# A change to a kernel

A Trainium2 kernel in raw Bass. Each change is traced through the code before it is run; then its result is given, and at the end why.

## The inputs

The reference program's inputs, by name, type and shape:

~~~text
L0_attn_x: float32 [1, 2048, 128]
L0_attn_Wq: float32 [128, 128]
L0_attn_bq: float32 [128]
L0_attn_Wk: float32 [128, 128]
L0_attn_bk: float32 [128]
L0_attn_Wv: float32 [128, 128]
L0_attn_bv: float32 [128]
L0_attn_q_conv: float32 [128, 4]
L0_attn_k_conv: float32 [128, 4]
L0_attn_v_conv: float32 [128, 4]
L0_attn_Wa: float32 [128, 16]
L0_attn_ba: float32 [16]
L0_attn_Wb: float32 [128, 16]
L0_attn_bb: float32 [16]
L0_attn_Wg: float32 [128, 128]
L0_attn_bg: float32 [128]
L0_attn_gn_scale: float32 [128]
L0_attn_gn_bias: float32 [128]
L0_attn_Wo: float32 [128, 128]
L0_attn_bo: float32 [128]
L0_ffn_Wr1: float32 [128, 64]
L0_ffn_br1: float32 [64]
L0_ffn_ln_scale: float32 [64]
L0_ffn_ln_bias: float32 [64]
L0_ffn_Wr2: float32 [64, 8]
L0_ffn_br2: float32 [8]
L0_ffn_W1: float32 [8, 128, 1024]
L0_ffn_b1: float32 [8, 1024]
L0_ffn_W2: float32 [8, 512, 128]
L0_ffn_b2: float32 [8, 128]
L1_attn_ln1_scale: float32 [128]
L1_attn_ln1_bias: float32 [128]
L1_attn_Wq: float32 [128, 16, 8]
L1_attn_bq: float32 [16, 8]
L1_attn_Wk: float32 [128, 16, 8]
L1_attn_bk: float32 [16, 8]
L1_attn_Wv: float32 [128, 16, 8]
L1_attn_bv: float32 [16, 8]
L1_attn_Wo: float32 [16, 8, 128]
L1_attn_bo: float32 [128]
L1_attn_ln2_scale: float32 [128]
L1_attn_ln2_bias: float32 [128]
L1_attn_W1: float32 [128, 512]
L1_attn_b1: float32 [512]
L1_attn_W2: float32 [512, 128]
L1_attn_b2: float32 [128]
L1_ffn_Win: float32 [128, 64]
L1_ffn_bin_: float32 [64]
L1_ffn_W1: float32 [64, 16]
L1_ffn_b1: float32 [64, 16]
L1_ffn_W2: float32 [64, 16]
L1_ffn_b2: float32 [64]
L1_ffn_Wout: float32 [64, 128]
L1_ffn_bout: float32 [128]
L2_attn_wq: float32 [128, 128]
L2_attn_wk: float32 [128, 128]
L2_attn_wv: float32 [128, 128]
L2_attn_wgq: float32 [128, 64]
L2_attn_wgk: float32 [128, 64]
L2_attn_wgv: float32 [128, 64]
L2_attn_r_out_w: float32 [64, 128]
L2_attn_gate_local_w: float32 [16, 8]
L2_attn_gate_remote_w: float32 [16, 8]
L2_attn_w_out: float32 [128, 128]
L2_ffn_W_r: float32 [128, 128]
L2_ffn_W_k: float32 [128, 128]
L2_ffn_W_v: float32 [128, 128]
L2_ffn_mu_r: float32 [128]
L2_ffn_mu_k: float32 [128]
L3_attn_Wq: float32 [128, 1024]
L3_attn_Wkv: float32 [128, 2048]
L3_attn_Wo: float32 [1024, 128]
L3_attn_bo: float32 [128]
L3_ffn_attn_nw: float32 [128]
L3_ffn_attn_nb: float32 [128]
L3_ffn_wg: float32 [128, 8]
L3_ffn_inter_w: float32 [8, 128, 512]
L3_ffn_inter_b: float32 [8, 512]
L3_ffn_output_w: float32 [8, 512, 128]
L3_ffn_output_b: float32 [8, 128]
L3_ffn_res_inter_w: float32 [128, 512]
L3_ffn_res_inter_b: float32 [512]
L3_ffn_res_output_w: float32 [512, 128]
L3_ffn_res_output_b: float32 [128]
L3_ffn_res_coef: float32 [128, 2]
~~~

## The kernel

This version passes the check below. Parts that the changes do not touch are left out, as marked.

~~~python
import math
from contextlib import ExitStack, contextmanager
import concourse.bass as bass
from concourse import mybir
F32 = mybir.dt.float32
ALU = mybir.AluOpType
ACT = mybir.ActivationFunctionType
AX = mybir.AxisListType
ds = bass.ds
P = 128
TOK = 2048
CH = 512
NCH = TOK // CH
NT = TOK // P
HEADS, HD = 16, 8
# ... lines 16 to 23 left out
def cs(c):
    return slice(c * CH, (c + 1) * CH)
@contextmanager
def stage(nc, *signals):
    sems = [nc.alloc_semaphore(f"{name}_{nc.next_id()}") for name in signals]
    with nc.Block() as block:
        yield (block, *sems)
    nc.clear_and_free_semaphores(sems)
    nc.all_engine_barrier()
# ... lines 33 to 45 left out
    at, n = {}, 0
# ... lines 47 to 49 left out
        at[name] = n
        n += rows
    return at, -(-n // P)
def constants(nc, m, inp, alloc, x_dram):
    at, tiles = row_of_vectors()
    m.at = at
# ... lines 56 to 66 left out
    with ExitStack() as own:
        rows = own.enter_context(sbuf(nc, "vector_rows", [P, tiles, P]))
        turned = own.enter_context(psum(nc, "vectors_turned", [P, tiles, CH]))
        with stage(nc, "rows_zeroed", "ones_set", "shaped", "rows_loaded", "vectors_turned", "cols_ready",
# ... lines 71 to 102 left out
            def load(eng, names):
                for name in names:
                    tile, r = divmod(at[name], P)
                    src = inp[name]
                    if len(src.shape) == 2:
                        src = src.rearrange("a b -> (a b)")
# ... lines 109 to 140 left out
        ps = own.enter_context(psum(nc, "x_turned", [P, NCH, CH]))
# ... lines 142 to 155 left out
        ps = own.enter_context(psum(nc, "y_turned", [P, NCH, CH]))
# ... lines 157 to 177 left out
def layernorm(nc, m, src, dst, eps, width=P, scale=None, bias=None, after=None, loads=()):
# ... lines 179 to 247 left out
SEG = 32
NSEG = TOK // SEG
PAIRS = SEG // 2
# ... lines 251 to 254 left out
    sb = lambda name, shape: own.enter_context(sbuf(nc, name, shape))
# ... lines 256 to 272 left out
        sb = lambda name, shape: own.enter_context(sbuf(nc, name, shape))
# ... lines 274 to 442 left out
        sb = lambda name, shape: own.enter_context(sbuf(nc, name, shape))
# ... lines 444 to 447 left out
        ps = own.enter_context(psum(nc, "proj", [P, 2, 4, CH]))
# ... lines 449 to 589 left out
def l0_recur(nc, m, r, w1, w2):
    with ExitStack() as own:
        sb = lambda name, shape: own.enter_context(sbuf(nc, name, shape))
# ... lines 593 to 601 left out
        half = lambda x: x[:].rearrange("p t k j -> p (t k j)").rearrange("p (j f) -> p j f", f=P)
# ... lines 603 to 613 left out
        with stage(nc, "z_set", "qa_ready", "bd_ready", "us_ready", "os_ready", "zs_ready", "zks_ready", "az_ready",
# ... lines 615 to 692 left out
            def _(pe):
# ... lines 694 to 700 left out
                def part(n):
# ... lines 702 to 796 left out
            def _(act):
# ... lines 798 to 802 left out
                def part(n):
# ... lines 804 to 849 left out
                def state_blocks(g):
# ... lines 851 to 856 left out
                    for h in range(HEADS):
                        act.activation(Sb[:, g % 2, :, h * HD:(h + 1) * HD], T[:, js(g), :], ACT.Copy,
                                       scale=m.head_ones[:, h * HD:h * HD + 1]).then_inc(s_blocks, 1)
# ... lines 860 to 944 left out
        sb = lambda name, shape: own.enter_context(sbuf(nc, name, shape))
# ... lines 946 to 949 left out
        ps = own.enter_context(psum(nc, "group_sums", [P, CH]))
# ... lines 951 to 997 left out
        sb = lambda name, shape: own.enter_context(sbuf(nc, name, shape))
# ... lines 999 to 1016 left out
def layer0(nc, m, inp):
    with ExitStack() as own:
        sb = lambda name, shape: own.enter_context(sbuf(nc, name, shape))
# ... lines 1020 to 1027 left out
        r.expert_rows = nc.dram_tensor(f"slots_out_{nc.next_id()}", [TILES * TILE, P], F32, kind="Internal").ap()
# ... lines 1029 to 1040 left out
ST = CAP // P
SLOTS = EXPERTS * CAP
DROPPED = float(2 * SLOTS)
def layer3_moe(nc, m, inp, r):
    with ExitStack() as own:
        sb = lambda name, shape: own.enter_context(sbuf(nc, name, shape))
        w1, w2 = sb("w_up3", [P, EXPERTS, FF]), sb("w_down3", [P, EXPERTS, FT, P])
        b2 = sb("b_down3", [P, EXPERTS, P])
        disp = nc.dram_tensor(f"dispatched_{nc.next_id()}", [SLOTS, P], F32, kind="Internal").ap()
        r.expert_rows = nc.dram_tensor(f"expert_rows_{nc.next_id()}", [SLOTS, P], F32, kind="Internal").ap()
# ... lines 1051 to 1058 left out
        sb = lambda name, shape: own.enter_context(sbuf(nc, name, shape))
# ... lines 1060 to 1222 left out
def moe_experts(nc, m, r, disp, w1, w2, b2, loaded, scattered):
    with ExitStack() as own:
        sb = lambda name, shape: own.enter_context(sbuf(nc, name, shape))
# ... lines 1226 to 1232 left out
        with stage(nc, "rows0", "rows1", "rows2", "rows3", "turned", "features", "up", "hidden", "down", "biased") as (
# ... lines 1234 to 1236 left out
            def _(sp):
                sp.wait_ge(scattered, 16 * NT)
                src = disp.rearrange("(n p) f -> p n f", p=P)
                for c in range(NCH):
                    sp.dma_start(slots[:, 4 * c:4 * c + 4, :], src[:, 4 * c:4 * c + 4, :]).then_inc(rows[c], 16)
                dst = r.expert_rows.rearrange("(e s p) f -> p e s f", s=ST, p=P)
                for e in range(EXPERTS):
                    sp.wait_ge(biased, e + 1)
                    sp.dma_start(dst[:, e, :, :], out[:, e, :, :]).then_inc(r.stored, 16)
                sp.wait_ge(r.stored, 16 * EXPERTS)
            @block.tensor
            def _(pe):
# ... lines 1249 to 1255 left out
                def down_of(e):
                    if e >= 2:
                        pe.wait_ge(biased, e - 1)
# ... lines 1259 to 1297 left out
def bias_out(dve, e, down, biased, dps, b2, out):
    dve.wait_ge(down, e + 1)
    dve.tensor_tensor(out[:, e, :, :], dps[:, e % 2, 0:CAP].rearrange("p (s f) -> p s f", f=P),
                      b2[:, e, :].unsqueeze(1).to_broadcast([P, ST, P]), ALU.add).then_inc(biased, 1)
def hidden_mlp_and_units(nc, m, w, src, base):
    FIRST = 3
    with ExitStack() as own:
        sb = lambda name, shape: own.enter_context(sbuf(nc, name, shape))
# ... lines 1306 to 1309 left out
        with stage(nc, "cleared", "up", "hidden", "down", "based", "added", "units_in", "units_ready", "relued", "summed",
# ... lines 1311 to 1313 left out
            def _(pe):
# ... lines 1315 to 1320 left out
                for c in range(NCH):
                    for f in range(FT):
                        if c:
                            pe.wait_ge(hidden, (c - 1) * FT + f + 1)
                        pe.matmul(ups[:, f, :], w.up[:, f * P:(f + 1) * P], src[:, cs(c)], start=True, stop=True).then_inc(up, 1)
# ... lines 1326 to 1383 left out
def layer1_attention(nc, m, inp):
    KEPS = 1e-3
    with ExitStack() as own:
        sb = lambda name, shape: own.enter_context(sbuf(nc, name, shape))
        y, q, xres = sb("l1_y", [P, TOK]), sb("phi_q", [P, TOK]), sb("x_res", [P, TOK])
        wq, wkv, wo, bkv = sb("w_q", [P, P]), sb("w_kv", [P, 2 * P]), sb("w_o", [P, P]), sb("b_kv", [1, 2 * P])
# ... lines 1390 to 1400 left out
        with ExitStack() as inner:
# ... lines 1402 to 1404 left out
            with stage(nc, "kv_tokens", "q_logits", "kv_raw", "k_ready", "v_ready", "kv_sum", "ones_set", "blocks", "q_ready",
# ... lines 1406 to 1409 left out
                def _(pe):
# ... lines 1411 to 1427 left out
                    for c in range(NCH):
                        pe.matmul(qps[:, c, :], wq[:], y[:, cs(c)], start=True, stop=True).then_inc(q_logits, 1)
# ... lines 1430 to 1456 left out
        with ExitStack() as inner:
# ... lines 1458 to 1460 left out
            with stage(nc, "num_ready", "den_ready", "logged", "inverted", "attn_ready", "projected", "res_ready", "res_biased") as (
                    block, num_ready, den_ready, logged, inverted, attn_ready, projected, res_ready, res_biased):
                @block.tensor
                def _(pe):
                    def project(c):
                        pe.wait_ge(attn_ready, c + 1)
                        if c >= 2:
                            pe.wait_ge(res_ready, c - 1)
                        pe.matmul(ops[:, c % 2, :], wo[:], q[:, cs(c)], start=True, stop=True).then_inc(projected, 1)
# ... lines 1470 to 1478 left out
                def _(act):
                    act.preload_act_table_set(LN_EXP)
                    for c in range(NCH):
# ... lines 1482 to 1484 left out
                        act.activation(inv[:, c, :], inv[:, c, :], ACT.Exp, scale=-1.0).then_inc(inverted, 1)
                @block.vector
                def _(dve):
                    def residual(c):
                        dve.wait_ge(projected, c + 1)
                        dve.scalar_tensor_tensor(out=xres[:, cs(c)], in0=ops[:, c % 2, :], scalar=m.col("L1_attn_bo"),
                                                 in1=m.xn[:, cs(c)], op0=ALU.add, op1=ALU.add).then_inc(res_ready, 1)
# ... lines 1492 to 1501 left out
        w.inp, w.out = sb("w_in", [P, 2, 2, w.U]), sb("w_out", [P, 2, P])
        w.w1, w.b1, w.w2 = sb("unit_w1", [P, w.INNER]), sb("unit_b1", [P, w.INNER]), sb("unit_w2", [P, w.INNER])
        w.ends = sb("unit_biases", [P, 2])
        half = lambda h: slice(h * w.U, (h + 1) * w.U)
# ... lines 1506 to 1514 left out
def layer2_ffn(nc, m, inp):
    with ExitStack() as own:
        sb = lambda name, shape: own.enter_context(sbuf(nc, name, shape))
# ... lines 1518 to 1524 left out
        ps = own.enter_context(psum(nc, "rk", [P, 4, CH]))
        vps = own.enter_context(psum(nc, "v", [P, 2, CH]))
        mus = ("L2_ffn_mu_r", "L2_ffn_mu_k")
        with stage(nc, "w_turned", "w_ready", "om_ready", "zeroed", "prev_ready", "first", "mixed", "r_logits", "k_logits",
# ... lines 1529 to 1558 left out
            def _(pool):
                pool.memset(prev[:, 0:1], 0.0).then_inc(zeroed, 1)
                pool.tensor_copy(prev[:, 1:TOK], m.xn[:, 0:TOK - 1]).then_inc(prev_ready, 1)
# ... lines 1562 to 1583 left out
WIN = 32
LAT, LH = 64, 8
NEG = -1e30
def l2_window(nc, m, inp, r):
# ... lines 1588 to 1590 left out
    with ExitStack() as own:
        sb = lambda name, shape: own.enter_context(sbuf(nc, name, shape))
# ... lines 1593 to 1596 left out
        wv = sb("w_v", [P, P])
# ... lines 1598 to 1608 left out
        with stage(nc, "padded", "k_cut", "masks_set", "v_zeroed", "q_masked", "x_copied", "v_raw", "scored",
# ... lines 1610 to 1624 left out
            def at(t, s, off):
                return t[:, s * KW + off:s * KW + off + KW] if isinstance(s, int) else t[:, ds(s * KW + off, KW)]
            G8 = [P, 8, KW]
            @block.gpsimd
            def _(pool):
                pool.memset(vm[:], 0.0).then_inc(v_zeroed, 1)
                pool.memset(xpad[:, 0:WIN], 0.0).then_inc(padded, 1)
                pool.tensor_copy(xpad[:, WIN:], m.xn[:]).then_inc(padded, 1)
# ... lines 1633 to 1635 left out
                for q in range(4):
                    part = mask[q * WIN:(q + 1) * WIN, :]
# ... lines 1638 to 1640 left out
                for q in range(4):
                    part = mask[q * WIN:(q + 1) * WIN, :]
# ... lines 1643 to 1649 left out
                def prepare(s, par):
                    if not before(s, 2):
                        pool.wait_ge(scored, s - 1)
                        pool.wait_ge(v_raw, s - 1)
# ... lines 1654 to 1672 left out
            def _(pe):
                pe.wait_ge(k_cut, 4)
                pe.wait_ge(padded, 3)
                def front(s, par):
# ... lines 1677 to 1684 left out
                    mm.then_inc(v_raw, 1)
# ... lines 1686 to 1690 left out
                    mm.then_inc(scored, 1)
# ... lines 1692 to 1716 left out
            def _(act):
                def exp(s, k):
                    act.wait_ge(less_max, s + 1)
                    act.activation(x[:, k], x[:, k], ACT.Exp).then_inc(exped, 1)
                def values(s, k):
                    if not before(s, 4):
                        act.wait_ge(out_raw, s - 3)
                    act.wait_ge(v_raw, s + 1)
                    for i in range(2):
                        rows = slice(64 * i, 64 * i + 64)
                        act.activation(vm[rows, k, :].rearrange("p (q n w e) -> p q n w e", q=2, w=4, e=HD)[:, :, 0:8, i, :],
                                       vps[rows, k % 2, 0:2 * P].rearrange("p (n q w e) -> p q n w e", q=2, w=2, e=HD)[:, :, :, i, :],
                                       ACT.Copy).then_inc(v_masked, 1)
                def pick(s, par):
                    act.wait_ge(out_raw, s + 1)
                    for a in range(4):
                        rows = slice(WIN * a, WIN * a + WIN)
                        act.activation(at(r.local, s, 0)[rows].rearrange("p (b i) -> p b i", b=2),
                                       ops[rows, par, 0:2 * P].rearrange("p (b a i) -> p b a i", b=2, a=4)[:, :, a, :],
                                       ACT.Copy).then_inc(local_ready, 1)
# ... lines 1737 to 1740 left out
                def body(s, k):
# ... lines 1742 to 1747 left out
                    act.activation(pt[:, par].rearrange("p a n -> p (a n)"), tps[:, par, :], ACT.Copy).then_inc(pt_ready, 1)
# ... lines 1749 to 1755 left out
            def _(dve):
# ... lines 1757 to 1759 left out
                def front(s, k):
# ... lines 1761 to 1763 left out
                    dve.wait_ge(scored, s + 1)
# ... lines 1765 to 1777 left out
                def middle(s, k):
                    dve.wait_ge(exped, s + 1)
# ... lines 1780 to 1792 left out
def l2_latent(nc, m, inp, r):
# ... lines 1794 to 1796 left out
    with ExitStack() as own:
        sb = lambda name, shape: own.enter_context(sbuf(nc, name, shape))
# ... lines 1799 to 1815 left out
        with stage(nc, "mask_set", "pooled", "kv_raw", "blocks", "q_raw", "q_ready", "scored", "shifted", "maxed",
# ... lines 1817 to 1836 left out
            def _(pool):
                pool.memset(lmask[:], 0.0).then_inc(mask_set, 1)
                pool.wait_ge(mask_set, 1)
                for q in range(4):
                    part = lmask[q * 32:(q + 1) * 32]
# ... lines 1842 to 1849 left out
            def _(pe):
# ... lines 1851 to 1855 left out
                def project(n):
                    if not before(n, 1):
                        pe.wait_ge(q_ready, n)
                    pe.matmul(qps[:, 0:P], wg[:, 0:2, :].rearrange("p a n -> p (a n)"), tile(m.xn, n), start=True, stop=True).then_inc(q_raw, 1)
                def score(n, par):
# ... lines 1861 to 1863 left out
                    pe.matmul(sps[:, par, :], gq[:, par, :], gk[:].rearrange("p h n -> p (h n)"), start=True, stop=True)\
                      .then_inc(scored, 1)
# ... lines 1866 to 1889 left out
            def _(act):
                def copy_q(n, par):
                    act.wait_ge(q_raw, n + 1)
                    if not before(n, 2):
                        act.wait_ge(scored, n - 1)
                    act.activation(gq[:, par, :], qps[:, 0:P], ACT.Copy).then_inc(q_ready, 1)
                def exp(n, k):
                    act.wait_ge(less_max, n + 1)
                    act.activation(x[:, k], x[:, k], ACT.Exp).then_inc(exped, 1)
                def body(n, k):
# ... lines 1900 to 1907 left out
                    act.activation(pt[:, par].rearrange("p a n -> p (a n)"), tps[:, par, :], ACT.Copy).then_inc(pt_ready, 1)
# ... lines 1909 to 1914 left out
            def _(dve):
                CHUNK = TOK // NL
                dve.tensor_reduce(pm[:], m.xn[:].rearrange("p (n c) -> p n c", c=CHUNK), AX.X, ALU.add).then_inc(pooled, 1)
# ... lines 1918 to 1936 left out
                def front(n, k):
# ... lines 1938 to 1941 left out
                    dve.wait_ge(scored, n + 1)
# ... lines 1943 to 1947 left out
                def middle(n, k):
                    dve.wait_ge(exped, n + 1)
# ... lines 1950 to 1968 left out
def layer2_attention(nc, m, inp):
    with ExitStack() as own:
        sb = lambda name, shape: own.enter_context(sbuf(nc, name, shape))
# ... lines 1972 to 1978 left out
        with ExitStack() as inner:
            r.k = inner.enter_context(sbuf(nc, "l2_k", [P, TOK]))
            with psum(nc, "qk_proj", [P, 2, NCH, CH]) as ps, stage(nc, "q_raw", "k_raw", "q_ready", "k_ready", "gates") as (
                    block, q_raw, k_raw, q_ready, k_ready, gates):
                @block.tensor
                def _(pe):
                    for c in range(NCH):
                        pe.matmul(ps[:, 0, c, :], w[:, 0, :], m.xn[:, cs(c)], start=True, stop=True).then_inc(q_raw, 1)
                        pe.matmul(ps[:, 1, c, :], w[:, 1, :], m.xn[:, cs(c)], start=True, stop=True).then_inc(k_raw, 1)
                @block.scalar
                def _(act):
                    for c in range(NCH):
                        act.wait_ge(q_raw, c + 1)
                        act.activation(r.q[:, cs(c)], ps[:, 0, c, :], ACT.Copy).then_inc(q_ready, 1)
                @block.vector
                def _(dve):
                    for i, name in enumerate(("L2_attn_gate_local_w", "L2_attn_gate_remote_w")):
                        dve.tensor_scalar(gate_w[:, i, :], m.head_ones[:], m.col(name), None, ALU.mult).then_inc(gates, 1)
                    for c in range(NCH):
                        dve.wait_ge(k_raw, c + 1)
# ... lines 1999 to 2005 left out
        with stage(nc, "logits", "gated", "rem_raw", "local_scaled", "rem_scaled", "mixed", "projected", "added") as (
                block, logits, gated, rem_raw, local_scaled, rem_scaled, mixed, projected, added):
            @block.tensor
            def _(pe):
                def project(c):
                    pe.wait_ge(mixed, c + 1)
                    if c >= 2:
                        pe.wait_ge(added, c - 1)
                    pe.matmul(ops[:, c % 2, :], w[:, 2, :], r.local[:, cs(c)], start=True, stop=True).then_inc(projected, 1)
                for c in range(NCH):
# ... lines 2016 to 2021 left out
                    if c:
                        project(c - 1)
                project(NCH - 1)
# ... lines 2025 to 2049 left out
F16 = mybir.dt.float16
def weave(a, b, early=0.0):
    out, i = [], 0
    for j, y in enumerate(b):
# ... lines 2054 to 2058 left out
def layer3_attention(nc, m, inp, r):
    H, DH = 16, 64
    SCALE, EPS = DH ** -0.5, 1e-8
    LIFT = 2.0 ** 14
    VW = 2 * DH + 1
    PAIRS = NT // 2
# ... lines 2065 to 2074 stand in the diff
    for p in range(2, NT + 2):
        for half in (1, 0):
            slot_of[p, half] = len(slots)
            slots.append((p, half))
    assert len(slots) % RING == 0
    for p in range(2):
        for half in (1, 0):
            slot_of[p, half] = slot_of[NT + p, half] - len(slots)
    def banks(p, half):
        s = slot_of[p, half] % RING
        return slice(2 * s, 2 * s + 2)
    exps_of = lambda p: (1, 0) if ORDER[p] >= NT // 2 else (0,)
# ... lines 2087 to 2089 left out
    def place(p):
        t = ORDER[p]
        return p // 2 % 2, (0 if p % 2 == 0 else ORDER[p - 1] + 1), t + 1
    held_by = lambda p: (p - 4, p - 3) if p in (0, 2) else (p - 4,)
    def wait(eng, sem, value):
        if not isinstance(value, int) or value > 0:
            eng.wait_ge(sem, value)
    def heads(eng, prologue, head, epilogue):
        prologue(lambda per_head, k, ahead=0: per_head * (ahead - 1) + k)
        def pair(i, first, last):
            for par in range(2):
                head(lambda per_head, k, ahead=0: i * (2 * per_head) + (par + ahead) * per_head + k,
                     par, i, first and par == 0, last and par == 1)
        for i in range(H // 2):
            pair(i, i == 0, i == H // 2 - 1)
        epilogue(lambda per_head, k, ahead=0: H * per_head + ahead * per_head + k)
    def heads_in_line(prologue, head, epilogue):
        prologue(lambda per_head, k, ahead=0: per_head * (ahead - 1) + k)
        for h in range(H):
            head(lambda per_head, k, ahead=0: (h + ahead) * per_head + k, h % 2, h, h == 0, h == H - 1)
        epilogue(lambda per_head, k, ahead=0: H * per_head + ahead * per_head + k)
    def shift(at, par, p, n=NT):
        d = p // n
        return (lambda per_head, k, ahead=0: at(per_head, k, ahead + d)), (par if d == 0 else 1 - par), p % n
    with ExitStack() as own:
        sb = lambda name, shape, dt=F32: own.enter_context(nc.sbuf_tensor(f"{name}_{nc.next_id()}", shape, dt))
# ... lines 2116 to 2124 stand in the diff
            pTh, pTl = sb("pT_high", [P, 2, BLOCKS, P], F16), sb("pT_low", [P, 2, BLOCKS, P], F16)
            tri = sb("past", [P, P])
            mx, bias = sb("half_max", [P, 2, 2]), sb("exp_bias", [P, NT])
            raw = sb("o_raw", [P, 2, NT, VW])
            den = sb("den", [P, 2, 2, NT])
# ... lines 2130 to 2140 stand in the diff
                turns_by = lambda p: 16 * (p // 4 + 1)
                PER_SLOT = NT // 4
                def turned_before(eng, turned, at, p):
                    for before in held_by(p):
                        now, _, b = shift(at, 0, before)
                        wait(eng, turned[b % 4], now(16 * PER_SLOT, turns_by(b)))
# ... lines 2147 to 2155 stand in the diff
                        wait(sp, summed, at(PAIRS, p // 2 + 1 - 2))
                        sp.dma_start_transpose(pTh[:, buf, b0:b0 + n, :], flat(ph[:, buf, b0:b0 + n, :]))\
                          .then_inc(high_turned[p % 4], 16)
                    def turn_low(at, p):
                        buf, b0, n = place(p)
                        wait(sp, p_low, at(NT, p + 1))
                        sp.dma_start_transpose(pTl[:, buf, b0:b0 + n, :], flat(pl[:, buf, b0:b0 + n, :]))\
                          .then_inc(low_turned[p % 4], 16)
                    def prologue(at):
                        sp.dma_start(wv[:], inp["L3_attn_Wkv"][:, ds(H * DH, H * DH)]).then_inc(wv_loaded, 16)
                        load(0)
                        load(1)
                    def head(at, par, h, first, last):
                        for p in range(NT):
                            if not first or p >= 1:
# ... lines 2171 to 2177 stand in the diff
                    heads_in_line(prologue, head, epilogue)
                @block.gpsimd
                def _(pool):
                    def finish(at, par, pair, piece):
                        n = slice(piece * NT // 2, (piece + 1) * NT // 2)
                        if piece == 0:
                            wait(pool, o_out, at(PAIRS, PAIRS))
                        part = lambda a: raw[:, par, n, a:a + DH]
                        pool.tensor_tensor(part(0), part(0), part(DH), ALU.add).then_inc(o_summed, 1)
                        wait(pool, o_summed, at(2, piece + 1))
                        wait(pool, den_inverted, at(1, 1))
                        pool.tensor_tensor(o_all[:, ds(pair, 1), n, par, :], part(0).unsqueeze(1),
                                           den[:, par, 1, n].unsqueeze(1).unsqueeze(3).to_broadcast([P, 1, NT // 2, DH]), ALU.mult)\
                            .then_inc(o_ready, 1)
                    def mask(at, p):
                        buf, b0, n = place(p)
                        wait(pool, exped, at(NEXP, exps_before(p + 1)))
                        diag = p32[:, buf, b0 + n - 1, :]
                        pool.tensor_tensor(diag, diag, tri[:], ALU.mult).then_inc(masked, 1)
                    def low(at, p):
                        buf, b0, n = place(p)
                        wait(pool, p_high, at(NT, p + 1))
                        turned_before(pool, low_turned, at, p)
                        pool.tensor_tensor(flat(pl[:, buf, b0:b0 + n, :]), flat(p32[:, buf, b0:b0 + n, :]),
                                           flat(ph[:, buf, b0:b0 + n, :]), ALU.subtract).then_inc(p_low, 1)
                    def prologue(at):
# ... lines 2204 to 2208 left out
                        pool.memset(tri[:], 1.0).then_inc(const_set, 1)
                        pool.memset(v2[:, :, :, 2 * DH:VW + 1], 1.0).then_inc(const_set, 1)
                        pool.wait_ge(const_set, 2)
                        pool.affine_select(out=tri[:], in_=tri[:], compare_op=ALU.is_ge, fill=0.0, base=0,
                                           pattern=[[-1, P]], channel_multiplier=1).then_inc(const_set, 1)
                        pool.wait_ge(const_set, 3)
                    def head(at, par, i, first, last):
                        for p in range(NT):
                            mask(at, p)
                            if not first or p >= 1:
                                low(*shift(at, par, p - 1)[::2])
# ... lines 2220 to 2222 left out
                    def epilogue(at):
                        low(*shift(at, 0, -1)[::2])
                        for piece in range(2):
                            finish(shift(at, 0, -1)[0], 1, H // 2 - 1, piece)
                    heads(pool, prologue, head, epilogue)
                @block.tensor
                def _(pe):
                    def free(at, p, half, first):
# ... lines 2231 to 2236 left out
                                slot, ahead = slot + len(slots), ahead - 1
                        p, half = slots[slot]
                        if first and ahead and p < NT:
                            return
                        now, _, p = shift(at, 0, p)
                        wait(pe, half_maxed, now(2 * NT, 2 * p + 2 - half, ahead))
# ... lines 2243 to 2257 stand in the diff
                    def scores(at, par, p, half):
# ... lines 2259 to 2272 stand in the diff
                    def add_up(at, par, pair, piece, pieces):
                        work = products(pair)
                        mine = work[piece * len(work) // pieces:(piece + 1) * len(work) // pieces]
                        for p, part, b in mine:
                            buf, b0, n = place(p)
                            if b == 0:
                                wait(pe, (high_turned, low_turned)[part][p % 4], at(16 * PER_SLOT, turns_by(p)))
                            if (p, part, b) == work[0]:
                                wait(pe, o_out, at(PAIRS, pair))
                                if pair == 0:
                                    wait(pe, const_set, 3)
                                    wait(pe, v_copied, at(4, 4))
                            mm = pe.matmul(o_pair[:, p % 2, 0:VW], (pTh, pTl)[part][:, buf, b0 + b, :], v2[:, par, b, 0:VW],
                                           start=(part == 0 and b == 0), stop=(part == 1 and b == n - 1))
                        if piece == pieces - 1:
                            mm.then_inc(summed, 1)
                    def head(at, par, i, first, last):
                        for s in range(PAIRS):
                            for i in range(2):
                                for half in (1, 0):
# ... lines 2293 to 2301 stand in the diff
                    def prologue(at):
                        pe.wait_ge(wv_loaded, 16)
                        for u in range(2 * NT):
                            if u >= 8:
                                pe.wait_ge(v_low, u - 7)
                            values(u // 2, u % 2, u % 8)
# ... lines 2308 to 2314 stand in the diff
                                    free(shift(at, 0, NT)[0], p, half, False)
                                scores(at, 1, NT + p, half)
                    def epilogue(at):
                        for pair in range(-LAG, 0):
                            now, v_par, k = shift(at, 0, pair, PAIRS)
                            add_up(now, v_par, k, 0, 1)
                    heads(pe, prologue, head, epilogue)
# ... lines 2322 to 2334 stand in the diff
                                       ACT.Copy).then_inc(v_high, 1)
                    def exp(at, p):
                        buf, b0, n = place(p)
                        wait(act, biased, at(NT, p + 1))
                        wait(act, p_low, at(NT, held_by(p)[-1] + 1))
                        for half in exps_of(p):
                            first, w = 8 * half, min(n - 8 * half, 8)
                            act.activation(flat(p32[:, buf, b0 + first:b0 + first + w, :]),
                                           flat(ps[:, banks(p, half), :])[:, 0:w * P], ACT.Exp,
                                           bias=bias[:, p:p + 1]).then_inc(exped, 1)
                    def copy_v(par, pair, piece):
                        n = slice(piece * NT // 4, (piece + 1) * NT // 4)
                        act.activation(v2[:, par, n, 0:2 * DH], v_all[:, pair, n, par, :] if isinstance(pair, int) else
                                       o_all[:, ds(pair, 1), n, par, :].bitcast(F16).rearrange("p o n d -> p (o n) d"), ACT.Copy)\
                           .then_inc(v_copied, 1)
                    def split(at, p):
                        buf, b0, n = place(p)
                        wait(act, masked, at(NT, p + 1))
                        turned_before(act, high_turned, at, p)
                        act.activation(flat(ph[:, buf, b0:b0 + n, :]), flat(p32[:, buf, b0:b0 + n, :]), ACT.Copy)\
                           .then_inc(p_high, 1)
                    def out(at, par, pair):
                        wait(act, summed, at(PAIRS, pair + 1))
                        if pair == 0:
                            wait(act, o_ready, at(2, -2))
                        act.activation(raw[:, par, 2 * pair:2 * pair + 2, :], o_pair[:, :, 0:VW], ACT.Copy).then_inc(o_out, 1)
                    def head(at, par, h, first, last):
                        for s in range(PAIRS):
                            exp(at, 2 * s)
                            if LAG < s <= LAG + 4 and not last:
                                if s == LAG + 1:
                                    wait(act, summed, at(PAIRS, 0))
                                copy_v(1 - par, h + par, s - LAG - 1)
                            if not first or s > LAG:
                                out(*shift(at, par, s - LAG - 1, PAIRS))
                            for i in range(2):
                                if i:
# ... lines 2372 to 2379 stand in the diff
                        for u in range(len(UNITS)):
                            high(at, 0, u, u % 8)
                        act.wait_ge(v_low, 2 * NT)
                        act.wait_ge(const_set, 2)
                        for piece in range(4):
                            copy_v(0, 0, piece)
                    def epilogue(at):
                        split(*shift(at, 0, -1)[::2])
                        for pair in range(-LAG - 1, 0):
                            out(*shift(at, 0, pair, PAIRS))
                    heads(act, prologue, head, epilogue)
# ... lines 2391 to 2406 stand in the diff
                                          v_all[:, 4 * g:4 * g + 4, n, :, 0:DH], ALU.subtract).then_inc(v_low, 1)
                    def maxima(at, p):
                        b = [banks(p, half) for half in range(2)]
                        now, _, p = shift(at, 0, p)
                        for half in (1, 0):
                            wait(dve, scored, now(2 * NT, 2 * p + 2 - half))
                            dve.tensor_reduce(mx[:, p % 2, half:half + 1], flat(ps[:, b[half], :]), AX.X, ALU.max, negate=True)\
                               .then_inc(half_maxed, 1)
                        wait(dve, half_maxed, now(2 * NT, 2 * p + 2))
                        wait(dve, exped, now(NEXP, exps_before(p + 1), -1))
                        dve.tensor_scalar(bias[:, p:p + 1], mx[:, p % 2, 0:1], mx[:, p % 2, 1:2], math.log(LIFT),
                                          ALU.min, ALU.add).then_inc(biased, 1)
                    def denominators(at, par):
                        wait(dve, o_out, at(PAIRS, PAIRS))
                        dve.tensor_scalar(den[:, par, 0, :], raw[:, par, :, 2 * DH], EPS * LIFT, None, ALU.add)\
                           .then_inc(den_set, 1)
                        wait(dve, den_set, at(1, 1))
                        dve.reciprocal(den[:, par, 1, :], den[:, par, 0, :]).then_inc(den_inverted, 1)
                    def head(at, par, i, first, last):
                        for s in range(PAIRS):
# ... lines 2427 to 2434 stand in the diff
                        for u in range(2 * NT):
                            values_low(u // 2, u % 2, u % 8)
                        for u in range(len(UNITS)):
                            low(at, 0, u, u % 8)
                        for p in range(2):
                            maxima(at, NT + p)
# ... lines 2441 to 2443 left out
        wo = own.enter_context(sbuf(nc, "w_o3", [P, H * DH // P, P]))
# ... lines 2445 to 2447 left out
        KT = H * DH // P
        load_all(nc, [(wo[:], inp["L3_attn_Wo"].rearrange("(k p) n -> p k n", p=P))])
        with stage(nc, "turned", "copied", "projected", "added") as (block, turned, copied, projected, added):
            @block.tensor
            def _(pe):
                def project(i):
                    c, k = divmod(i, KT)
                    pe.wait_ge(copied, i + 1)
                    pe.matmul(ops[:, c, :], wo[:, k, :], oT[:, i % 2, :], start=(k == 0), stop=(k == KT - 1)).then_inc(projected, 1)
                for i in range(NCH * KT):
# ... lines 2458 to 2460 left out
                    for n in range(4):
                        mm = pe.transpose(tps[:, i % 2, n * P:(n + 1) * P], o_all[:, k, ORDER.index(4 * c + n), :, :].rearrange("p r d -> p (r d)"), m.ident[:])
                    mm.then_inc(turned, 1)
                    if i:
                        project(i - 1)
                project(NCH * KT - 1)
            @block.scalar
            def _(act):
                for i in range(NCH * KT):
# ... lines 2470 to 2472 left out
                    act.activation(oT[:, i % 2, :], tps[:, i % 2, :], ACT.Copy).then_inc(copied, 1)
# ... lines 2474 to 2479 left out
def build(nc, inp, out):
    with ExitStack() as own:
        m = Named()
        alloc = lambda name, shape: own.enter_context(sbuf(nc, name, shape))
        m.x = alloc("x_features", [P, TOK])
        m.xn = alloc("xn_features", [P, TOK])
        constants(nc, m, inp, alloc, inp["L0_attn_x"])
        turn_in(nc, m)
        for branches in ((layer0,), (layer1_attention,), (layer2_attention, layer2_ffn)):
            layernorm(nc, m, m.x, m.xn, LN_EPS)
# ... lines 2490 to 2517 left out
~~~

## The check

Each version is built for the chip and then run in the instruction-level simulator with its race detector on. The run must end, and the outputs must be finite and agree with the reference within bounds. A version can fail by a data race, a semaphore race, a deadlock, NaN or inf, wrong values, a read of memory that it has not written, or a refusal by the build. The simulator fills memory that was never written with NaN and refuses most reads of bytes that still belong to an earlier tile.

## Change 1, to the kernel above

~~~diff
--- before.py
+++ after.py
@@ -2065,10 +2065,9 @@
     LAG = 2
     ORDER = [NT - 1 - p // 2 if p % 2 == 0 else p // 2 for p in range(NT)]
     BLOCKS = NT + 1
-    hi = slice(DH, P)
-    UNITS = [("k", 0), ("k", 1), ("k", 2), ("k", 3), ("q", 0), ("q", 3), ("q", 1), ("q", 2)]
-    unit_count = lambda u: u % NCH + 1
-    assert len(UNITS) == PAIRS
+    lo, hi = slice(0, DH), slice(DH, P)
+    UNITS = [0, 3, 1, 2]
+    UNIT_STEP = PAIRS // len(UNITS)
     UBANK, OBANK = 6, 7
     RING = 3
     slots, slot_of = [None], {}
@@ -2116,9 +2115,9 @@
         o_all = sb("o_all", [P, H // 2, NT, 2, DH])
         with ExitStack() as inner:
             sb = lambda name, shape, dt=F32: inner.enter_context(nc.sbuf_tensor(f"{name}_{nc.next_id()}", shape, dt))
-            wq, wk, wv = sb("w_q2", [P, 2, 2, DH]), sb("w_k2", [P, 2, 2, DH]), sb("w_v", [P, H * DH])
+            wkq, wv = sb("w_kq", [P, 2, 2, DH]), sb("w_v", [P, H * DH])
             v_all = o_all[:].bitcast(F16)
-            qs2, kh2, kl2 = (sb(n, [P, 2, TOK], F16) for n in ("q_pair", "k_high", "k_low"))
+            k2, qh2, ql2 = (sb(n, [P, 2, TOK], F16) for n in ("k_pair", "q_high", "q_low"))
             v2 = sb("v_pair", [P, 2, NT, VW + 1], F16)
             p32 = sb("p", [P, 2, BLOCKS, P])
             ph, pl = sb("p_high", [P, 2, BLOCKS, P], F16), sb("p_low", [P, 2, BLOCKS, P], F16)
@@ -2130,11 +2129,11 @@
             ps = inner.enter_context(psum(nc, "scores", [P, 8, CH]))
             flat = lambda x: x.rearrange("p b c -> p (b c)")
             o_pair = ps[:, OBANK, :].rearrange("p (r c) -> p r c", r=2)
-            with stage(nc, "wv_loaded", "w_loaded0", "w_loaded1", "const_set", "q_raw", "k_raw", "v_raw", "q_high", "q_low", "k_highs",
-                       "k_lows", "v_high", "v_low", "v_copied", "scored", "half_maxed", "biased", "exped", "masked",
+            with stage(nc, "wv_loaded", "w_loaded0", "w_loaded1", "const_set", "kq_raw", "v_raw", "q_high", "q_low", "k_high",
+                       "k_low", "v_high", "v_low", "v_copied", "scored", "half_maxed", "biased", "exped", "masked",
                        "p_high", "p_low", "hT0", "hT1", "hT2", "hT3", "lT0", "lT1", "lT2", "lT3",
                        "summed", "o_out", "den_set", "den_inverted", "o_summed", "o_ready") as (
-                    block, wv_loaded, w_loaded0, w_loaded1, const_set, q_raw, k_raw, v_raw, q_high, q_low, k_highs, k_lows, v_high, v_low,
+                    block, wv_loaded, w_loaded0, w_loaded1, const_set, kq_raw, v_raw, q_high, q_low, k_high, k_low, v_high, v_low,
                     v_copied, scored, half_maxed, biased, exped, masked, p_high, p_low,
                     hT0, hT1, hT2, hT3, lT0, lT1, lT2, lT3, summed, o_out, den_set, den_inverted, o_summed, o_ready):
                 high_turned, low_turned = (hT0, hT1, hT2, hT3), (lT0, lT1, lT2, lT3)
@@ -2147,9 +2146,8 @@
                 @block.sync
                 def _(sp):
                     def load(h):
-                        for dst, src in ((wq, inp["L3_attn_Wq"]), (wk, inp["L3_attn_Wkv"])):
-                            for r in range(2):
-                                sp.dma_start(dst[:, h % 2, r, :], src[:, ds(h * DH, DH)]).then_inc((w_loaded0, w_loaded1)[h % 2], 16)
+                        for r, src in enumerate((inp["L3_attn_Wkv"], inp["L3_attn_Wq"])):
+                            sp.dma_start(wkq[:, h % 2, r, :], src[:, ds(h * DH, DH)]).then_inc((w_loaded0, w_loaded1)[h % 2], 16)
                     def turn_high(at, p):
                         buf, b0, n = place(p)
                         wait(sp, p_high, at(NT, p + 1))
@@ -2171,7 +2169,7 @@
                                 turn_low(*shift(at, par, p - 1)[::2])
                             turn_high(at, p)
                             if p == 5 and not last and h + 2 < H:
-                                wait(sp, q_raw, at(NCH, NCH))
+                                wait(sp, kq_raw, at(NCH, NCH))
                                 load(h + 2)
                     def epilogue(at):
                         turn_low(*shift(at, 0, -1)[::2])
@@ -2243,15 +2241,12 @@
                         if half in exps_of(p):
                             wait(pe, exped, now(NEXP, exps_by(p, half), ahead))
                     def unit_free(at, u):
-                        kind = UNITS[u - 1][0]
-                        wait(pe, q_low if kind == "q" else k_lows, at(NCH, unit_count((u - 1) % PAIRS), 1 if u else 0))
+                        wait(pe, q_low, at(2 * NCH, 2 * u, 1))
                     def project(at, par, u, b):
-                        kind, c = UNITS[u]
                         if u == 0:
-                            wait(pe, (w_loaded0, w_loaded1)[par], at(32, 64 - 32 * par, 1))
-                        w, done = (wq, q_raw) if kind == "q" else (wk, k_raw)
-                        pe.matmul(ps[:, b, :], w[:, par, :, :].rearrange("p r d -> p (r d)"), m.xn[:, cs(c)],
-                                  start=True, stop=True).then_inc(done, 1)
+                            wait(pe, (w_loaded0, w_loaded1)[par], at(16, 32 - 16 * par, 1))
+                        pe.matmul(ps[:, b, :], wkq[:, par, :, :].rearrange("p r d -> p (r d)"), m.xn[:, cs(UNITS[u])],
+                                  start=True, stop=True).then_inc(kq_raw, 1)
                     def values(n, g, b):
                         pe.matmul(ps[:, b, :], m.xn[:, n * P:(n + 1) * P], wv[:, g * CH:(g + 1) * CH],
                                   start=True, stop=True).then_inc(v_raw, 1)
@@ -2259,14 +2254,11 @@
                         b = banks(p, half)
                         now, par, p = shift(at, par, p)
                         if p == 0 and half == 1:
-                            wait(pe, k_lows, now(NCH, NCH))
-                            wait(pe, q_low, now(NCH, 2))
-                        if p == NT // 2 and half == 1:
-                            wait(pe, q_low, now(NCH, NCH))
-                        q = qs2[:, par, ORDER[p] * P:(ORDER[p] + 1) * P]
-                        for k, start in ((kh2, True), (kl2, False)):
+                            wait(pe, q_low, now(2 * NCH, 2 * NCH))
+                        tile = slice(ORDER[p] * P, (ORDER[p] + 1) * P)
+                        for q, start in ((qh2, True), (ql2, False)):
                             for i in range(2):
-                                mm = pe.matmul(ps[:, b.start + i, :], q, k[:, par, cs(2 * half + i)], start=start, stop=not start)
+                                mm = pe.matmul(ps[:, b.start + i, :], q[:, par, tile], k2[:, par, cs(2 * half + i)], start=start, stop=not start)
                         mm.then_inc(scored, 1)
                     def products(pair):
                         return [(p, part, b) for p in (2 * pair, 2 * pair + 1) for part in range(2) for b in range(ORDER[p] + 1)]
@@ -2293,9 +2285,9 @@
                                     if not (last and s == PAIRS - 1):
                                         free(at, 2 * s + 2 + i, half, first)
                                         scores(at, par, 2 * s + 2 + i, half)
-                                    if (i, half) == (0, 0) and not last:
-                                        unit_free(at, s)
-                                        project(at, 1 - par, s, UBANK)
+                                    if (i, half) == (0, 0) and s % UNIT_STEP == 0 and not last:
+                                        unit_free(at, s // UNIT_STEP)
+                                        project(at, 1 - par, s // UNIT_STEP, UBANK)
                                     if (i, half) != (0, 1) and (not first or s >= LAG):
                                         now, v_par, pair = shift(at, par, s - LAG, PAIRS)
                                         add_up(now, v_par, pair, 2 * i + 1 - half - 1, 3)
@@ -2308,7 +2300,6 @@
                         for u in range(len(UNITS)):
                             pe.wait_ge(v_low, 2 * NT - 7 + u)
                             project(at, 0, u, u % 8)
-                        pe.wait_ge(q_low, NCH)
                         for p in range(2):
                             for half in (1, 0):
                                 if (p, half) == (1, 0):
@@ -2322,13 +2313,11 @@
                 @block.scalar
                 def _(act):
                     def high(at, par, u, b):
-                        kind, c = UNITS[u]
-                        if kind == "q":
-                            wait(act, q_raw, at(NCH, unit_count(u), 1))
-                            act.activation(qs2[:, par, cs(c)], ps[:, b, :], ACT.Copy, scale=SCALE).then_inc(q_high, 1)
-                        else:
-                            wait(act, k_raw, at(NCH, unit_count(u), 1))
-                            act.activation(kh2[:, par, cs(c)], ps[:, b, :], ACT.Copy).then_inc(k_highs, 1)
+                        here = cs(UNITS[u])
+                        wait(act, kq_raw, at(NCH, u + 1, 1))
+                        act.activation(k2[lo, par, here], ps[lo, b, :], ACT.Copy).then_inc(k_high, 1)
+                        for part in (hi, lo):
+                            act.activation(qh2[part, par, here], ps[hi, b, :], ACT.Copy, scale=SCALE).then_inc(q_high, 1)
                     def values_high(n, g, b):
                         act.wait_ge(v_raw, 2 * n + g + 1)
                         act.activation(v_all[:, 4 * g:4 * g + 4, n, :, 0:DH], ps[:, b, :].rearrange("p (h r d) -> p h r d", r=2, d=DH),
@@ -2372,8 +2361,8 @@
                                     exp(at, 2 * s + 1)
                                 if not first or s + i:
                                     split(*shift(at, par, 2 * s + i - 1)[::2])
-                                if i and not last:
-                                    high(at, 1 - par, s, UBANK)
+                                if i and s % UNIT_STEP == 0 and not last:
+                                    high(at, 1 - par, s // UNIT_STEP, UBANK)
                     def prologue(at):
                         for u in range(2 * NT):
                             values_high(u // 2, u % 2, u % 8)
@@ -2391,16 +2380,13 @@
                 @block.vector
                 def _(dve):
                     def low(at, par, u, b):
-                        kind, c = UNITS[u]
-                        if kind == "q":
-                            wait(dve, q_high, at(NCH, unit_count(u), 1))
-                            low_part = qs2[hi, par, cs(c)]
-                            dve.scalar_tensor_tensor(out=low_part, in0=ps[hi, b, :], scalar=SCALE, in1=low_part,
+                        here = cs(UNITS[u])
+                        wait(dve, k_high, at(NCH, u + 1, 1))
+                        dve.tensor_tensor(k2[hi, par, here], ps[lo, b, :], k2[lo, par, here], ALU.subtract).then_inc(k_low, 1)
+                        wait(dve, q_high, at(2 * NCH, 2 * u + 1, 1))
+                        for part in (hi, lo):
+                            dve.scalar_tensor_tensor(out=ql2[part, par, here], in0=ps[hi, b, :], scalar=SCALE, in1=qh2[hi, par, here],
                                                      op0=ALU.mult, op1=ALU.subtract).then_inc(q_low, 1)
-                        else:
-                            wait(dve, k_highs, at(NCH, unit_count(u), 1))
-                            dve.tensor_tensor(kl2[:, par, cs(c)], ps[:, b, :], kh2[:, par, cs(c)], ALU.subtract)\
-                               .then_inc(k_lows, 1)
                     def values_low(n, g, b):
                         dve.wait_ge(v_high, 2 * n + g + 1)
                         dve.tensor_tensor(v_all[:, 4 * g:4 * g + 4, n, :, DH:2 * DH], ps[:, b, :].rearrange("p (h r d) -> p h r d", r=2, d=DH),
@@ -2427,8 +2413,8 @@
                             for i in range(2):
                                 if not (last and s == PAIRS - 1):
                                     maxima(at, 2 * s + 2 + i)
-                                if i and not last:
-                                    low(at, 1 - par, s, UBANK)
+                                if i and s % UNIT_STEP == 0 and not last:
+                                    low(at, 1 - par, s // UNIT_STEP, UBANK)
                             if s == 3 and not first:
                                 denominators(*shift(at, par, -1)[:2])
                     def prologue(at):
~~~

### Trace

Step 1. Hunks in order.
- 2065: `UNITS` falls from 8 (kind, chunk) pairs to `[0, 3, 1, 2]`, and `UNIT_STEP = 8 // 4 = 2`. `lo` is partitions 0-63, `hi` is 64-127.
- 2116: `wkq` replaces `wq` and `wk`; `k2, qh2, ql2` replace `qs2, kh2, kl2`.
- 2130: semaphore `kq_raw` replaces `q_raw, k_raw`; `k_high, k_low` replace the old k names.
- 2147, 2171: `load` issues two DMAs instead of four, and the reload waits on `kq_raw`.
- 2243: `unit_free` and `project` get new counts and operands.
- 2259: `scores` waits on `q_low` only and reads `qh2, ql2` against `k2`.
- 2293, 2372, 2427: units run only on even `s`.
- 2308: `pe.wait_ge(q_low, NCH)` is removed from the PE prologue.
- 2322: ACT `high` becomes three activations per unit.
- 2391: DVE `low` becomes three instructions per unit.

Step 2. Arithmetic. `wkq[:, par, 0]` is K and `[.., 1]` is Q, so a projection leaves k in `ps[lo]` and q in `ps[hi]`. `k2` becomes [k high; k - k high]. `qh2` holds q high on both halves, `ql2` holds the low part on both halves. Then `qh2·k2 + ql2·k2` is (qh+ql)(kh+kl), the same product as before. `in0 * SCALE - qh2[hi]` has the right sign. The values agree.

Step 3. Weight counts. Two DMAs at 16 give 32 per head. `at(16, 32 - 16 * par, 1)` in the prologue with par 0 is 0 + 32 = 32. In head 2i (projecting par 1) it is 32i + 16 + 16 = 32(i+1). In head 2i+1 (projecting par 0) it is 32i + 32 + 32 = 32(i+2). These are the full totals of each parity semaphore. The reload of head h+2 waits for `kq_raw` 4h+4, which is the last projection of head h. Weights are safe.

Step 4. Operand legality. `dve.tensor_tensor(k2[hi..], ps[lo..], k2[lo..])` has one PSUM input, and a single SBUF input. The `scalar_tensor_tensor` forms have the same shape: in0 in PSUM, in1 in SBUF, both at partition 64. Neither is the two-SBUF-input form in different quadrants about which the Trainium skill's "VectorE: DVE Perf Modes" warns. Outputs are SBUF fp16 at partitions 0 or 64. SBUF use falls by one 1 KiB weight tile.

Step 5. Counts of `low` and `high`. ACT increments `k_high` once and `q_high` twice per unit, first for `hi`, then for `lo`. Prologue, unit u: DVE waits `k_high` >= u+1, then `wait(dve, q_high, at(2 * NCH, 2 * u + 1, 1))`, which is 1, 3, 5, 7. So for unit 3 the required value is 7, while ACT reaches 8 only with its second copy. What needs the 8th increment? DVE reads only `qh2[hi]`, so its data is ready at 7. PE in `scores` waits `q_low` >= 8, and both q_low increments of unit 3 follow only from `q_high` >= 7. No printed line waits for 8 before the next head's units.

Step 6. Is `qh2[lo]` for unit 3 read too early? Unit 3 is chunk 2, tiles 8 to 11. The prologue scores use ORDER[0] = 15 (chunk 3, unit 1) and ORDER[1] = 0 (chunk 0, unit 0), both finished before `q_high` 7 on the in-order ACT queue. Tile 11 comes at p = 8, behind `free` waits on `exped`, incremented by ACT exps that ACT issues after the prologue. The read of this buffer is ordered.

Step 7. The same late activation also reads PSUM: `act.activation(qh2[part, par, here], ps[hi, b, :], ...)` with part `lo`. In the prologue b is `u % 8`, so unit 3 uses bank 3. Who writes bank 3 next? `slots` starts with one None and then 32 entries, length 33. (16,1) has index 29, so slot_of[0,1] = -4, [0,0] = -3, [1,1] = -2, [1,0] = -1. Modulo 3: 2, 0, 1, 2. Banks are therefore 4-5, 0-1, 2-3, 4-5.
PE prologue: the printed guard `if (p, half) == (1, 0)` puts `free` before the last of these only. Scores (0,1) waits `q_low` 8, then (0,0) writes banks 0-1, then (1,1) writes banks 2 and 3 with no further wait. The matmul into bank 3 writes all 128 partitions. The only thing ordering it is `q_low` 8, hence `q_high` 7. ACT's 8th copy reads `ps[hi, 3, :]` and is not covered. A write after read is left open.
Could `pe.wait_ge(q_low, NCH)` have helped if kept? It concerned a DVE count of 4 and would not cover this either. `v_low` waits precede the units, so they do not close it.

Step 8. Is there an earlier conflict? In the prologue DVE's first `scalar_tensor_tensor` for unit u reads `ps[hi, b, :]` as soon as `q_high` is 2u+1, exactly when ACT starts its second read of `ps[hi, b, :]`. Both touch bank b, quadrants 2 and 3. The skill's "PSUM — Partial Sum Buffer" states that ScalarE-read with VectorE-read on one bank × quadrant raises PSUM_COLLISION, reads against reads included. The guard orders only the first copy. This arises from unit 0 in the prologue. By contrast the k step is apart: DVE reads `ps[lo]` (quadrants 0-1) while ACT reads `ps[hi]`.

Step 9. Steady-state reuse of bank 6. `unit_free` waits `q_low` 8(h+1)+2u. At s = 2, `free` for (6,1) waits for the exp of (4,0), which ACT issues after unit 0's copies at s = 0, so the overwrite is ordered there.

Step 10. Deadlock. At s = 0 PE needs `q_low` 8(h+1), complete from the previous head. At s = 2, 4, 6 it needs the previous unit, which ACT and DVE issue two steps earlier. All three engines skip odd s alike. No cycle appears. Buffers `k2, qh2, ql2` alternate by par, and exps of the current head stand after all scores of the previous one.

Step 11. Weighing. Values, counts of weights, space and progress hold. In the prologue the off-by-one-copy wait `2 * u + 1` leaves ACT's second read of `ps[hi, b]` unordered with DVE's read of the same bank and quadrants, and unordered with PE's scores write to bank 3. The missing order exists on every schedule, whatever the timing, so a race detector is expected to report it before any value is compared. Forecast: a data race on PSUM.

Verdict before the run: it fails with a data race (chance of passing: 8 in 100).

### Result

The version failed with a data race.

~~~text
PsumBankConflict: PSUM bank conflict (core 0): DVE READ(scores_9972) and the earlier Activation READ(scores_9972) both use PSUM bank 0, partitions 64-95, and nothing orders them: the earlier instruction is Activation instruction #1073 and engine DVE is only synchronized with Activation instructions through #1072.
Prior Instruction I-21089 : ACT Activation out=[dt.float16@q_high_9959_set:[[4096, 64], [1, 512]]] in=[dt.float32@scores_9972_set+262144:[[4096, 64], [1, 512]], 0, 0.125, 0] func=ActivationFunctionType.Copy  update:S[q_high_9979]++1
Current Instruction I-23447 : DVE TensorScalarPtr wait:S[q_high_9979]>=1 out=[dt.float16@q_low_9960_set+262144:[[4096, 64], [1, 512]]] in=[dt.float32@scores_9972_set+262144:[[4096, 64], [1, 512]], 0.125, dt.float16@q_high_9959_set+262144:[[4096, 64], [1, 512]]] op0=AluOpType.mult reverse0=False op1=AluOpType.subtract reverse1=False apply_transpose=False is_tensor_scalar_addr=False is_scalar_tensor_tensor=True is_tensor_tensor_scan=False negate_second_output=False  update:S[q_low_9980]++1
~~~

## Trying a fix

Step 8 found it. Activation instruction #1073 is unit 0's second `q_high` copy, reading `ps[hi, b, :]` in bank 0, partitions 64-95. The DVE instruction waits `q_high` >= 1, which `2 * u + 1` yields at u = 0, so it is synchronized only through #1072.

~~~diff
--- before.py
+++ after.py
@@ -2384,5 +2384,5 @@
                         wait(dve, k_high, at(NCH, u + 1, 1))
                         dve.tensor_tensor(k2[hi, par, here], ps[lo, b, :], k2[lo, par, here], ALU.subtract).then_inc(k_low, 1)
-                        wait(dve, q_high, at(2 * NCH, 2 * u + 1, 1))
+                        wait(dve, q_high, at(2 * NCH, 2 * u + 2, 1))
                         for part in (hi, lo):
                             dve.scalar_tensor_tensor(out=ql2[part, par, here], in0=ps[hi, b, :], scalar=SCALE, in1=qh2[hi, par, here],
~~~

`2 * u + 2` counts both copies of each unit, so DVE reads the bank after ACT has finished. `q_low` then also carries that order to PE, for the prologue scores into bank 3 and for the reuse of `UBANK`. ACT issues the two copies back to back and waits on nothing between them, so no cycle arises. No space is added. The remaining risk is a second fault in the new counts or in lines left out; the recount finds none. Chance of passing: 88 in 100.

The patched version passed the check.

The run confirms that waiting for `2 * u + 2` suffices for the check; the patched version was not run on a chip. The patch cures the fault and gives up only the overlap of ACT's second copy with DVE's two q reads, which was the fault. The forecast's "DVE reads the bank after ACT has finished" is too wide: the k subtraction still reads `ps[lo]` after `k_high` alone, in other quadrants. No other printed place needs mending.

## Why change 1 failed

The deciding rule is in the message and in the Trainium skill's "PSUM — Partial Sum Buffer": two engines may not use one bank and quadrant unordered, reads included. Before the change each unit had one ACT copy and a DVE wait that counted it.

A chip would be harmed too when the reads overlap: the page gives `PSUM_COLLISION`, with mostly wrong data for the colliding readers.

The trace in hindsight. The trace's forecast was right, and step 8 decided it. The first result settles the ACT/DVE overlap for unit 0.

Step 7's second fault, scores (1,1) writing bank 3 while ACT's eighth `q_high` copy may still read it, was never reported on its own. Its slot sums and banks recount correctly. The patched version lacks it: for unit 3 of the prologue DVE waits for `q_high` 8 before the `q_low` increments that PE needs. Step 9's ordering through `free` rests partly on left-out lines of that function, but the patched version no longer needs it, since `unit_free` waits for a `q_low` count that follows both copies.

To carry over. When one engine's unit is split into several copies that read the same PSUM bank and quadrant, check that the other engine's access there is ordered against every one of those copies, by a wait that counts the last of them or by some other chain, and not just against the one that produces its data, even if both only read.
